# A change to a kernel

A Trainium2 kernel in raw Bass. Each change is traced through the code before it is run; then its result is given, and at the end why.

## The inputs

The reference program's inputs, by name, type and shape:

~~~text
L0_attn_x: float32 [1, 2048, 128]
L0_attn_ln1_w: float32 [128]
L0_attn_mu_r: float32 [128]
L0_attn_mu_k: float32 [128]
L0_attn_mu_v: float32 [128]
L0_attn_mu_w: float32 [128]
L0_attn_mu_g: float32 [128]
L0_attn_Wr: float32 [128, 128]
L0_attn_Wk: float32 [128, 128]
L0_attn_Wv: float32 [128, 128]
L0_attn_Wg: float32 [128, 128]
L0_attn_Wo: float32 [128, 128]
L0_attn_w0: float32 [128]
L0_attn_wA: float32 [128, 64]
L0_attn_wB: float32 [64, 128]
L0_attn_u: float32 [16, 8]
L0_attn_gn_w: float32 [16, 8]
L0_attn_gn_b: float32 [16, 8]
L0_attn_ln2_w: float32 [128]
L0_attn_ffn_w1: float32 [128, 512]
L0_attn_ffn_w2: float32 [512, 128]
L0_ffn_w_switch: float32 [128, 8]
L0_ffn_b_switch: float32 [8]
L0_ffn_w1: float32 [8, 128, 512]
L0_ffn_b1: float32 [8, 512]
L0_ffn_w2: float32 [8, 512, 128]
L0_ffn_b2: float32 [8, 128]
L0_c: float32 [1, 128]
L0_wmod: float32 [128, 768]
L1_attn_in_proj_w: float32 [512, 128]
L1_attn_conv_w: float32 [256, 1, 4]
L1_attn_conv_b: float32 [256]
L1_attn_x_proj_w: float32 [296, 256]
L1_attn_dt_proj_w: float32 [256, 8]
L1_attn_dt_proj_b: float32 [256]
L1_attn_A_log: float32 [256, 16]
L1_attn_D_param: float32 [256]
L1_attn_out_proj_w: float32 [128, 256]
L1_ffn_gate_w: float32 [16, 128]
L1_ffn_expert_bias: float32 [16]
L1_ffn_w_gate: float32 [16, 128, 128]
L1_ffn_w_up: float32 [16, 128, 128]
L1_ffn_w_down: float32 [16, 128, 128]
L1_ffn_shared_gate_w: float32 [128, 128]
L1_ffn_shared_up_w: float32 [128, 128]
L1_ffn_shared_down_w: float32 [128, 128]
L1_c: float32 [1, 128]
L1_wmod: float32 [128, 768]
~~~

## The kernel

This version passes the check below. Parts that the changes do not touch are left out, as marked.

~~~python
from contextlib import ExitStack
import concourse.bass as bass
from concourse import mybir
P = 128
T = 2048
N = 512
NCH = T // N
WD_AT = 38600
ARENA_W = WD_AT + 3 * 17 * P
NT = T // P
H, DK = 16, 8
LORA = 64
F = 512
NF = F // P
E0 = 8
CAP = int(0.5 * T / E0)
EPS_LN, EPS_RMS, EPS_GN = 1e-5, 1e-6, 1e-5
GATE_FLOOR = 0.25
NS = 16
DI = 2
KC = 4
DTR = 8
# ... lines 23 to 25 left out
LAG = 4
# ... lines 27 to 39 left out
GATE_AT = {start + k: (i, k) for i, start in enumerate((34, NQ + 5, NQ + 10, NQ + 22)) for k in range(5)}
TURN_AT = {48: 0, NQ + 11: 1, NQ + 16: 2, NQ + 29: 3}
TURN_BANK = (2, 1, 1, 1)
TAKEN = -2.7182817e38
LAG_E = 2
# ... lines 45 to 55 stand in the diff
CST = {"head_sum": P, "gn_mean": P, "gn_centre": P, "reduce": 2 * 32, "spread": DK * P}
CSTB = {"iota": E0 * CAP, "tri": P, "ones": P, "rank": NT * E0, "seg": NT * E0, "iota_p": E0, "b_switch": NT * E0,
        "w_switch": E0, "b1": E0 * NF, "b2": E0 * P}
WC = {"in": 2 * DI * P, "xp": DI * (DI * P + 3 * 2 * NS + DTR), "dtp": DI * P, "out": DI * P, "gate": E1, "g_bias": NT // NCH * E1}
BC3 = 3 * 2 * NS
XPW = DI * P + 3 * 2 * NS + DTR
WA = {"Wr": P, "Wk": P, "Wv": P, "Wg": P, "Wo": P, "wA": LORA, "wB": P, "w1": F, "w2": F}
def columns(widths):
    at, out = 0, {}
# ... lines 65 to 68 left out
def each_chunk(*steps):
    return [(s, i) for i in range(NCH) for s in steps]
# ... lines 71 to 80 left out
def one(*steps):
    return [(s, 0) for s in steps]
def sequences():
    pe, act, dve, pool = [], [], [], []
    engines = {"pe": pe, "act": act, "dve": dve, "pool": pool}
    def add(to, *parts):
        for part in parts:
            to.extend(part)
# ... lines 89 to 133 left out
    add(act, ln_act, one("r_exp"), [("h_turned", q) for q in range(NCH)], one("ones_r"),
        [("slot_diag", t) for t in range(NT)], [("scale_diag", t) for t in range(NT)], each_chunk("slots"), one("buf0"), [("e_relu", 1)])
    add(dve, ln_dve, one(*R_STEPS), *([("h_turned_lo", i)] + [("onehot", 4 * i + j) for j in range(4)] for i in range(NCH)), one("buf1"),
        [("e_relu", 0)])
# ... lines 138 to 179 stand in the diff
    for q in range(NQ + TURNS + LAG_E):
        i, n = divmod(q, NS)
        m = q - NQ
        mi, e = divmod(m, E1 + 1)
# ... lines 184 to 189 stand in the diff
                pe.append(("g_turn", TURN_AT[q]))
            if m < TURNS:
                pe += [(f"hg{e}", mi), (f"hu{e}", mi)] + ([(f"w{e}", mi)] if e < E1 else [])
        if LAG <= q < NQ + LAG:
            y = (q - LAG) % NS
# ... lines 195 to 204 stand in the diff
            pool.append(("w_lo", SPLIT_AT[q]))
        if q - 1 in TURN_AT:
            act.append(("g_turned", TURN_AT[q - 1]))
        if 0 <= m < TURNS:
            act.append((f"silu{e}", mi))
        if 1 <= m <= TURNS:
            act.append((f"h_hi{(m - 1) % (E1 + 1)}", (m - 1) // (E1 + 1)))
        if q + 1 < NQ:
            dve.append((f"dbu{(q + 1) % NS}", (q + 1) // NS))
# ... lines 214 to 221 stand in the diff
        if q in GATE_AT:
            j, part = GATE_AT[q]
            dve += [(step, j) for step in G_STEPS[part] if step != "g_score" or j < NCH - 1]
# ... lines 225 to 237 left out
def build(nc, X_in, vec_in, core_in, cst_in, wA_in, wmod_in, cstB_in, wB1_in, wB2_in, wC_in, sel_in, eyeb_in, wD_in, out):
# ... lines 239 to 253 left out
    with ctx:
# ... lines 255 to 258 left out
        vec_loaded, core_loaded, wmod_loaded, cst_loaded, wa_loaded, cstb_loaded, wb_loaded, wc_loaded, out_stored = map(
# ... lines 260 to 264 left out
        def upto(step, i=0):
            engine, n = count[step, i]
            return finished[engine], n
        def done(step, i=0):
            engine, n = count[step, i]
            assert order[engine].pop(0) == (step, i), (step, i)
            return finished[engine], 1
# ... lines 272 to 279 left out
        core = sb("core", [P, core_n])
# ... lines 281 to 284 left out
        BC = sb("bc", [96, T], bf16)
        EYEB = sb("eyeb", [P, P], bf16)
        CARRY = sb("carry", [P, DI * NS])
        ABASE = sb("abase", [P, DI * NS])
        with nc.sbuf_tensor("arena", [P, WD_AT], f32) as ARENA:
            pass
        def over_arena(name, at, n, dt):
            assert at + n <= ARENA_W, (name, at + n)
            with nc.sbuf_tensor(f"below_{name}", [P, at], f32), nc.sbuf_tensor(name, [P, n], dt) as t:
                return t[:]
        ps = ctx.enter_context(nc.psum_tensor("ps", [P, 8 * N], f32))
        def col(name):
            k = VEC.index(name)
            return vec[:, k:k + 1]
        def area(at, n):
            return ARENA[:, at:at + n]
# ... lines 301 to 303 left out
        def C(name, part=slice(None)):
            a, w = cst_at[name]
            return cst[part, a:a + w]
        def W(name, part=slice(None)):
            a, w = wa_at[name]
            return wA[part, a:a + w]
        def CB_(name):
            a, w = cb_at[name]
            return cstB[:, a:a + w]
        def WC_(name):
            a, w = wc_at[name]
            return wC[:, a:a + w]
        wd_flat = over_arena("wD", WD_AT, 3 * (E1 + 1) * P, f32r)
        SV = T + 1
        S = area(0, DK * SV).rearrange("p (v t) -> p v t", v=DK)
# ... lines 319 to 322 left out
        at = DK * SV
# ... lines 324 to 337 left out
        cst = area(at + wa_n, cst_n)
        spread_r = over_arena("spread_r", at + wa_n + cst_at["spread"][0], DK * P, f32r)
        assert at + wa_n + cst_n <= WD_AT, at + wa_n + cst_n
# ... lines 341 to 352 stand in the diff
        YB = over_arena("y", WD_AT, 2 * E0 * P, f32r).rearrange("p (s e m) -> p s e m", s=2, e=E0)
        ONES_R = over_arena("ones_r", place_at[1] - 300, P, f32r)
        DG2 = HLN
        at = DK * SV + 7 * T
        BUF = area(at, E0 * CAP)
        HS = area(at + 1024, 2 * N).rearrange("p (s f t) -> p s f t", s=2, f=NF)
# ... lines 359 to 361 left out
        ST = area(0, ST_RING * N).rearrange("p (k t) -> p k t", k=ST_RING)
        te_at, xbp_at, wide_at = 8200, 12296, 16400
        assert te_at + 2 * T <= xbp_at and xbp_at + DI * (T + 3) <= wide_at
# ... lines 365 to 371 stand in the diff
        ring = lambda buf, s: buf.rearrange("p (s t) -> p s t", s=s)
        CBR = ring(area(at, C_RING * N), C_RING)
        DBU = ring(area(at + C_RING * N, DBU_RING * N), DBU_RING)
        assert at + (C_RING + DBU_RING) * N <= WD_AT
        WM = 3 * (E1 + 1)
        whi_at = ST_RING * N
        prc_at = whi_at + WM * P
        raw_at = prc_at + PR_RING * N
# ... lines 380 to 392 stand in the diff
        at = 16400 + 2 * DI * T
        HWP = over_arena("h_parts", at, 8 * N, f32r).rearrange("p (s r t) -> p s r t", s=2, r=4)
        at += DI * T
# ... lines 396 to 400 left out
        CS = [TF[:, i * N + 320:(i + 1) * N].bitcast(bf16).rearrange("p (t r) -> p t r", r=96) for i in range(NCH)]
        hd_bank = lambda i: 2 * (i % 2)
        def ch(buf, i, off=0):
            return buf[:, i * N + off:(i + 1) * N + off]
        def half(h, i, rows=P):
            return ps[0:rows, (4 * h + i) * N:(4 * h + i + 1) * N]
        def bank(b, lo=0, hi=P):
            return ps[lo:hi, b * N:(b + 1) * N]
# ... lines 409 to 417 left out
        def _(sp):
            sp.dma_start(core[:], core_in).then_inc(core_loaded, 16)
            for i in range(NCH):
                sp.dma_start(ch(X, i), ch(X_in, i)).then_inc(x_loaded[i], 16)
                if i == 0:
                    sp.dma_start(vec[:], vec_in).then_inc(vec_loaded, 16)
            sp.dma_start(wmod, wmod_in).then_inc(wmod_loaded, 16)
            sp.dma_start(cst, cst_in).then_inc(cst_loaded, 16)
            sp.dma_start(wA, wA_in).then_inc(wa_loaded, 16)
            sp.dma_start(wC[:], wC_in).then_inc(wc_loaded, 16)
            sp.dma_start(EYEB[:], eyeb_in).then_inc(wc_loaded, 16)
            sp.dma_start(sel[:], sel_in).then_inc(wc_loaded, 16)
            sp.wait_ge(*upto("prod7", NCH - 1))
            sp.wait_ge(*upto("o", NCH - 1))
# ... lines 432 to 438 stand in the diff
                sp.dma_start(raw_part(k), wD_in[:, wd_part(k), :]).then_inc(wd_loaded[k], 16)
            for i in range(NCH):
                sp.wait_ge(*upto("x_out", i))
                sp.dma_start(out[:, i * N:(i + 1) * N], X[:, i * N:(i + 1) * N]).then_inc(out_stored, 16)
            sp.wait_ge(out_stored, 16 * NCH)
        @block.tensor
        def _(pe):
            mm = nc.tensor.matmul
# ... lines 447 to 460 left out
            for layer in range(2):
                for k in range(6):
                    j = 6 * layer + k
                    last = mm(ps[:, 7 * N + j:7 * N + j + 1], wmod[:, layer, k * P:(k + 1) * P],
# ... lines 465 to 551 left out
            def slot_spread():
# ... lines 553 to 557 left out
            for t in range(NT):
# ... lines 559 to 562 left out
                for part in range(2):
                    for j in range(2):
                        last = mm(bank(3 * j), HT[:, part, t * P:(t + 1) * P], OH1[:, t % 2, j * N:(j + 1) * N],
# ... lines 566 to 570 left out
            def e_up(e):
                for f in range(NF):
                    last = mm(bank(6 + e % 2)[:, f * P:(f + 1) * P], w1B[:, e, f * P:(f + 1) * P], BUF[:, e * CAP:(e + 1) * CAP], start=True, stop=True)
# ... lines 574 to 577 left out
            for e in range(E0):
# ... lines 579 to 584 left out
                for f in range(NF):
                    last = mm(o, HS[:, e % 2, f, :], w2B[:, e, f, :], start=False, stop=(f == NF - 1))
# ... lines 587 to 589 left out
                if e < NCH:
# ... lines 591 to 593 left out
                    mm(bank(4 + e % 2), CB_("ones"), ch(DG2, e), start=True, stop=True).then_inc(*done("scale_spread", e))
            pe.wait_ge(*upto("y_lo", E0 - 1))
            def combine(i):
# ... lines 597 to 603 stand in the diff
                pe.wait_ge(*upto("scales", i))
                mm(half(1, i), CORE_("centre"), ch(X, i), start=True, stop=True).then_inc(*done("centreE", i))
            def var_e(i):
                pe.wait_ge(*upto("sqE", i))
                pe.wait_ge(*upto("moe_sum", i))
                mm(half(0, i), CORE_("mean"), ch(TE, i), start=True, stop=True).then_inc(*done("varE", i))
            def in_proj(step, col0, i, bank_read):
                a = wc_at["in"][0] + col0
                for c in range(DI):
                    pe.wait_ge(*upto(bank_read[c], i))
                    mm(half(1 - c, i), wC[:, a + c * P:a + (c + 1) * P], ch(HC, i), start=True, stop=True).then_inc(*done(f"{step}{c}", i))
            def xb(i):
# ... lines 616 to 622 stand in the diff
            combine(2)
            var_e(0)
# ... lines 625 to 627 left out
            pe.wait_ge(wc_loaded, 48)
            xb(0)
            centre_e(2)
            var_e(2)
# ... lines 632 to 666 stand in the diff
                        pe.wait_ge(*upto("g_turned", 0))
                    pe.wait_ge(*upto(f"sc{n}_{c}", i))
                    mm(bank(c + 2 * (i % 2)), CORE_("eye"), PRC[:, (2 * q + c) % PR_RING, :], start=(n == 0), stop=(n == NS - 1)).then_inc(*done(f"y{n}_{c}", i))
            def m_out(i):
                a = wc_at["out"][0]
                for c in range(DI):
                    pe.wait_ge(*upto(f"gated_{c}", i))
                    last = mm(bank(2 * (i % 2)), wC[:, a + c * P:a + (c + 1) * P], ch(U[:, c, :], i), start=(c == 0), stop=(c == DI - 1))
# ... lines 675 to 681 left out
            def g_router(i):
                pe.wait_ge(*upto("modF", i))
                for t in range(NT // NCH):
                    last = mm(bank(2 * (i % 2) + 1)[:, t * E1:(t + 1) * E1], HD[:, (4 * i + t) * P:(4 * i + t + 1) * P], WC_("gate"), start=True, stop=True)
                last.then_inc(*done("g_router", i))
            def g_turn(i):
# ... lines 688 to 695 left out
                for t in range(NT // NCH):
                    last = nc.tensor.transpose(o[:, t * P:(t + 1) * P], CS[i][:, t, :], EYEB[:])
# ... lines 698 to 717 left out
            def expert_turn(m):
# ... lines 719 to 730 left out
                pe.wait_ge(*(expert("hh{}", m - 1) if m else upto(f"st{NS - 1}_0", NCH - 1)))
                product(bank(6), 3 * e + 1, x, None).then_inc(*done(f"hu{e}", i))
                if e < E1:
                    if e == 0:
                        pe.wait_ge(*upto("g_turned", i))
                        pe.wait_ge(*(expert("hw{}", m - 2) if m else upto(f"st{NS - 1}_1", NCH - 1)))
                    else:
# ... lines 738 to 752 stand in the diff
                if m < TURNS:
                    expert_turn(m)
                if m < LAG:
# ... lines 756 to 759 left out
        def _(act):
            A = nc.scalar.activation
# ... lines 762 to 869 left out
            def e_relu(e):
# ... lines 871 to 873 left out
                for f in range(NF):
                    last = A(HS[:, e % 2, f, :], bank(6 + e % 2)[:, f * P:(f + 1) * P], ACT.Relu, bias=expert_b1(e, f))
                last.then_inc(*done("e_relu", e))
            e_relu(1)
            for e in range(E0):
# ... lines 879 to 882 left out
                if e < NCH:
                    act.wait_ge(*upto("scale_spread", e))
                    A(ch(SCB, e), bank(4 + e % 2), ACT.Copy, scale=modcol(0, GB)).then_inc(*done("scales", e))
            def stats_e(i):
                square_of("sqE", half(1, i), TE, ["centreE"], i)
                rsqrt_of("E", 0, TE, col("eps5"), ["varE"], i)
            def xb_copy(i):
# ... lines 890 to 895 stand in the diff
            stats_e(2)
            xb_copy(1)
            stats_e(3)
            a0 = VEC.index("A0_0")
            A(ABASE[:], vec[:, a0:a0 + DI * NS], ACT.Exp).then_inc(*done("a_exp"))
            nc.scalar.preload_act_table_set("silu_and_others")
            def proj_out(i):
# ... lines 903 to 947 stand in the diff
                act.wait_ge(*upto("lnF", i))
                A(ch(TF, i), ch(TF, i), ACT.Exp, scale=-0.5).then_inc(*done("rsF", i))
# ... lines 950 to 961 left out
            def decays(q):
# ... lines 963 to 967 left out
                for c in range(DI):
                    if q:
                        act.wait_ge(*turn(f"st{{}}_{c}", q - 1))
                    if n == 0:
                        act.wait_ge(*upto(f"dtg_{c}", i))
                    A(bank(6 + c), ch(DTG[:, c, :], i), ACT.Exp,
# ... lines 974 to 986 stand in the diff
                    split(SPLIT_AT[q])
                if q - 1 in TURN_AT:
# ... lines 989 to 1010 left out
        def _(dve):
            tt, ts, stt = nc.vector.tensor_tensor, nc.vector.tensor_scalar, nc.vector.scalar_tensor_tensor
# ... lines 1013 to 1172 left out
            dve.wait_ge(*upto("dispatch", NT - 1))
            nc.vector.tensor_copy(BUF[:, N:2 * N], bank(3)).then_inc(*done("buf1"))
            def e_relu(e):
# ... lines 1176 to 1178 left out
                for f in range(NF):
                    last = ts(HS[:, e % 2, f, :], bank(6 + e % 2)[:, f * P:(f + 1) * P], expert_b1(e, f), 0.0, ALU.add, ALU.max)
# ... lines 1181 to 1193 stand in the diff
                    e_relu(e + 2)
                if e < NCH:
                    stt(ch(HB, e), ch(SLB, e), 0.5, ch(HB, e), ALU.is_lt, ALU.mult).then_inc(*done("kept_x", e))
            def moe_sums(i):
                dve.wait_ge(*upto("kept_x", i))
                dve.wait_ge(*upto(f"combine{E0 - 1}", i))
# ... lines 1200 to 1203 left out
            def norm_e(i):
                norm_of("E", 1, HC, TE, 1, CA, SA, i)
            def bc_r1(i):
# ... lines 1207 to 1250 stand in the diff
                if n == 0:
                    dve.wait_ge(*upto("du_1", i))
                if q >= DBU_RING // DI:
# ... lines 1254 to 1353 left out
        def _(pool):
            mul = lambda o, a, b: nc.gpsimd.tensor_tensor(o, a, b, ALU.mult)
# ... lines 1356 to 1371 left out
            for i in range(NCH):
                pool.wait_ge(*upto("gn_affine", i))
                mul(ch(O, i), ch(O, i), ch(G, i)).then_inc(*done("gn_gate", i))
            for i in range(NCH):
                pool.wait_ge(*upto("f_x_hi", i))
                nc.gpsimd.tensor_tensor(ch(f_x_parts[:, 1, :], i), ch(M0, i), ch(f_x_parts[:, 0, :], i).bitcast(f32), ALU.subtract).then_inc(*done("f_x_lo", i))
            for i in range(NCH):
                for f in (0, 2):
                    pool.wait_ge(*upto(f"f_hi{f}", i))
# ... lines 1381 to 1412 stand in the diff
                    mul(ch(U[:, c, :], i), ch(U[:, c, :], i), ch(Z[:, c, :], i)).then_inc(*done(f"gated_{c}", i))
            def times_c(q):
                i, n = divmod(q, NS)
                for c in range(DI):
                    pool.wait_ge(*upto(f"st{n}_{c}", i))
                    pool.wait_ge(*upto(f"c_copy{n}", i))
                    if q >= LAG:
                        pool.wait_ge(*turn(f"y{{}}_{c}", q - LAG))
# ... lines 1421 to 1434 left out
                for k, j in side_steps("pool", q):
                    side[k](j)
            for q in range(NQ):
# ... lines 1438 to 1445 stand in the diff
            for q in range(TURNS):
                i, e = divmod(q, E1 + 1)
# ... lines 1448 to 1451 left out
                nc.gpsimd.tensor_tensor(HWP[:, 1, q % 4, :], (HW if e < E1 else HH)[:, q % 2, :], HWP[:, 0, q % 4, :].bitcast(f32),
                                        ALU.subtract).then_inc(*done(f"h_lo{e}", i))
        assert not any(order.values()), {k: v[:3] for k, v in order.items()}
def kernel(**inputs):
# ... lines 1456 to 1458 left out
    a = {k: np.asarray(v) for k, v in inputs.items()}
    def by_value(w, axis):
        s = w.shape
# ... lines 1462 to 1468 stand in the diff
             w2=L0["ffn_w2"].reshape(NF, P, P).transpose(1, 0, 2).reshape(P, F))
    wA = np.concatenate([w[n] for n in WA], 1)
    wmod = np.stack([a["L0_wmod"], a["L1_wmod"]], 1)
    F0 = {k[7:]: v for k, v in a.items() if k.startswith("L0_ffn_")}
    M = {k[8:]: v for k, v in a.items() if k.startswith("L1_attn_")}
# ... lines 1474 to 1476 left out
    xp = M["x_proj_w"].T.reshape(DI, P, -1)
    dt_c, bc_c, gate_c = xp[:, :, :DTR], xp[:, :, DTR:DTR + 2 * NS], xp[:, :, DTR + 2 * NS:]
    xp = np.concatenate([gate_c, bc_c, bc_c, bc_c, dt_c], 2).transpose(1, 0, 2).reshape(P, -1)
    dtp = np.zeros((P, DI * P), np.float32)
    dtp[BC3:BC3 + DTR] = M["dt_proj_w"].T
    wc = {"in": M["in_proj_w"].T, "xp": xp, "dtp": dtp, "out": M["out_proj_w"].T.reshape(DI, P, P).transpose(1, 0, 2).reshape(P, -1),
          "gate": F1["gate_w"].T, "g_bias": np.broadcast_to(np.tile(F1["expert_bias"], NT // NCH), (P, NT // NCH * E1))}
# ... lines 1484 to 1487 left out
    for c in range(DI):
        part = slice(c * P, (c + 1) * P)
# ... lines 1490 to 1507 left out
    core = np.concatenate([c[n].astype(np.float32) for n in CORE], 1)
# ... lines 1509 to 1511 left out
    c = {"iota": row(1 + np.arange(E0 * CAP)), "tri": np.triu(np.ones((P, P))), "ones": np.ones((P, P)),
         "rank": row(np.tile(E0 - experts, NT)), "seg": row(np.tile(np.arange(NT) > 0, E0)),
         "iota_p": slots, "b_switch": row(np.tile(F0["b_switch"], NT)), "w_switch": F0["w_switch"],
# ... lines 1515 to 1524 left out
    for name, v in arrays.items():
        arrays[name] = v = np.ascontiguousarray(v)
        aps.append(nc.dram_tensor(f"in_{name}", v.shape, mybir.dt.from_np(v.dtype), kind="ExternalInput").ap())
# ... lines 1528 to 1531 left out
~~~

## The check

Each version is built for the chip and then run in the instruction-level simulator with its race detector on. The run must end, and the outputs must be finite and agree with the reference within bounds. A version can fail by a data race, a semaphore race, a deadlock, NaN or inf, wrong values, a read of memory that it has not written, or a refusal by the build. The simulator fills memory that was never written with NaN and refuses most reads of bytes that still belong to an earlier tile.

## Change 1, to the kernel above

~~~diff
--- before.py
+++ after.py
@@ -45,11 +45,15 @@
 WD_PARTS, WD_STEP = 9, 6
 SPLIT_AT = {18 + 4 * k: k for k in range(WD_PARTS)}
 CARRY_TURNS = 2
-DU_AT = {2: 1, 6: 2, 10: 3}
+GATE_PE = {0: [("gate0", 1)], 1: [("gate1", 1)], 2: [("gate0", 2)], 3: [("gate1", 2)],
+           4: [("gate0a", 3)], 5: [("gate0", 3)], 6: [("gate1a", 3)], 7: [("gate1", 3)]}
+GATE_ACT = {1: (0, 1), 2: (1, 1), 3: (0, 2), 4: (1, 2), 6: (0, 3), 8: (1, 3)}
+STEP_POOL = {4: ("dtg_0", 1), 6: ("dtg_1", 1), 8: ("du_0", 1), 10: ("du_1", 1), 12: ("dtg_0", 2), 14: ("dtg_1", 2), 16: ("du_0", 2), 20: ("du_1", 2),
+             24: ("dtg_0", 3), 28: ("dtg_1", 3), 32: ("du_0", 3), 36: ("du_1", 3)}
 C_RING, DBU_RING, PR_RING, ST_RING = 4, 6, 2 * LAG, 8
 ROUTE_SCALE = 2.826
 VEC = ["ln1_w", "mu_r", "mu_k", "mu_v", "mu_w", "mu_g", "w0", "u", "gn_w", "gn_b", "ln2_w",
-       "c0", "c1", "eps5", "eps6",
+       "c0", "c1", "eps5", "eps6", "two",
        "dt_b0", "dt_b1", "D0", "D1", "cb0", "cb1"] + [f"cw{c}_{j}" for c in range(DI) for j in range(KC)] + \
     [f"A{c}_{n}" for c in range(DI) for n in range(NS)]
 CORE = {"centre": P, "mean": P, "eye": P}
@@ -138,42 +142,27 @@
     for e in range(E0):
         pe += [("e_down", e)] + ([("e_up", e + 2)] if e + 2 < E0 else []) + ([("scale_spread", e)] if e < NCH else [])
         act += [("y_hi", e)] + ([("e_relu", e + 2)] if e + 2 < E0 and e % 2 else []) + ([("scales", e)] if e < NCH else [])
-        dve += [(f"place{(2 * e + j) % E0}", (2 * e + j) // E0) for j in range(2)] + \
+        dve += [(f"place{(3 * e + j) % E0}", (3 * e + j) // E0) for j in range(3)] + \
             [("y_lo", e)] + ([("e_relu", e + 2)] if e + 2 < E0 and e % 2 == 0 else []) + ([("kept_x", e)] if e < NCH else [])
     combine = lambda i: [(f"combine{e}", i) for e in range(E0)]
     places = lambda i: [(f"place{e}", i) for e in range(E0)]
     xb, z = (lambda i: [("xb0", i), ("xb1", i)]), (lambda i: [("z0", i), ("z1", i)])
     sums = lambda i: [("moe_sum", i), ("moe_scaled", i)]
     norm_e = lambda i: [("normE", i), ("modE", i)]
-    conv = lambda c, i: [(f"conv{c}_{j}", i) for j in range(KC)]
-    ln_rs, xb_copy = (lambda i: [("lnE", i), ("rsE", i)]), (lambda i: [("xb0_copy", i), ("xb1_copy", i)])
+    conv = lambda c, i: ([("xb1_scaled", i)] if c else []) + [(f"conv{c}_{j}", i) for j in range(KC - 1)]
+    ln_rs, xb_copy = (lambda i: [("lnE", i), ("rsE", i)]), (lambda i: [("xb0_copy", i), ("xb0_scaled", i), ("xb1_copy", i)])
+    u, z_silu, dt = (lambda i: [("u0", i), ("u1", i)]), (lambda i: [("z0_silu", i), ("z1_silu", i)]), (lambda i: [("dt0", i), ("dt1", i)])
+    raw, sp = (lambda i: [("bc_hi", i), ("dt_raw_copy", i)]), (lambda i: [("sp_0", i), ("sp_1", i)])
     add(pe, combine(0), combine(1), [("centreE", 0)], combine(2), [("varE", 0), ("centreE", 1)], combine(3), [("varE", 1)], xb(0),
-        [("centreE", 2), ("varE", 2)], xb(1), [("centreE", 3), ("varE", 3)], z(0), xb(2), z(1), xb(3))
-    add(act, [("sqE", 0)], ln_rs(0), [("sqE", 1)], ln_rs(1), xb_copy(0), [("sqE", 2)], ln_rs(2), xb_copy(1), [("sqE", 3)], ln_rs(3), one("a_exp"))
-    add(dve, sums(0), places(2), one("xb_zero"), sums(1), places(3), norm_e(0), sums(2), sums(3), norm_e(1), conv(0, 0), norm_e(2), conv(1, 0), norm_e(3))
-    add(pool, [(s, 0) for s in ("xp_hi", "xp_lo")], each_chunk("x_moe"))
-    for i in range(NCH + 1):
-        if i < NCH:
-            act += [("u0", i), ("z0_silu", i), ("u1", i), ("z1_silu", i)]
-            pool += [(f"{s}{c}", i) for c in range(DI) for s in ("u_hi", "u_lo")]
-            pe += [("bc", i), ("gate0", i)]
-            if i < 2:
-                pe += z(i + 2)
-                act += xb_copy(i + 2)
-            if i + 1 < NCH:
-                dve += conv(0, i + 1)
-        if i:
-            act += [(s, i - 1) for s in ("bc_hi", "dt_raw_copy", "gate0_tanh", "bc_mid", "gate1_tanh")]
-            dve.append(("bc_r1", i - 1))
-            pool.append(("bc_lo", i - 1))
-        if i + 1 < NCH:
-            dve += conv(1, i + 1)
-        if i < NCH:
-            pe += [("gate1", i), ("dt0", i), ("dt1", i)]
-    act += [(f"sp_{c}", i) for i in range(NCH) for c in range(DI)]
-    add(dve, one("a_neg", "st_zero"), [(f"dtg_{c}", i) for i in range(NCH) for c in range(DI)])
-    pool += [("du_0", 0), ("du_1", 0)]
-    dve += [("dbu0", 0)]
+        [("centreE", 2), ("varE", 2)], xb(1), [("centreE", 3), ("varE", 3)], xb(2), z(0), xb(3),
+        [("bc", 0), ("gate0", 0)], z(1), [("gate1", 0), ("bc", 1)], dt(0), z(2), dt(1), [("bc", 2)], z(3), dt(2), [("bc", 3)], dt(3))
+    add(act, [("sqE", 0)], ln_rs(0), [("sqE", 1)], ln_rs(1), xb_copy(0), [("sqE", 2)], ln_rs(2), xb_copy(1), [("sqE", 3)], ln_rs(3), one("a_exp"),
+        xb_copy(2), u(0), xb_copy(3), z_silu(0), raw(0), [("gate0_tanh", 0)], u(1), [("bc_mid", 0)], z_silu(1), [("gate1_tanh", 0)], raw(1),
+        u(2), z_silu(2), [("bc_mid", 1)], raw(2), u(3), z_silu(3), sp(0), [("bc_mid", 2)], raw(3), sp(1), sp(2), sp(3), [("bc_mid", 3)])
+    add(dve, sums(0), places(3), one("xb_zero"), sums(1), norm_e(0), sums(2), norm_e(1), sums(3), conv(0, 0), norm_e(2), conv(1, 0), norm_e(3),
+        conv(0, 1), conv(1, 1), conv(0, 2), [("bc_r1", 0)], conv(1, 2), [("bc_r1", 1)], conv(0, 3), conv(1, 3), one("a_neg", "st_zero"), [("bc_r1", 2), ("bc_r1", 3)],
+        [("dtg_0", 0), ("dtg_1", 0), ("dbu0", 0)])
+    add(pool, each_chunk("x_moe"), [("bc_lo", 0), ("bc_lo", 1), ("bc_lo", 2), ("du_0", 0), ("du_1", 0), ("bc_lo", 3)])
     def side_add(engine, q):
         for k, j in side_steps(engine, q):
             engines[engine].extend((step, j) for step in side_names(engine, k, j))
@@ -184,6 +173,8 @@
         if q < NQ:
             act += [(f"c_copy{n}", i), (f"dec{n}_0", i), (f"dec{n}_1", i)]
             pe += [(f"b{n}", i), (f"c{n}", i)]
+            if q < LAG:
+                pe += GATE_PE[q]
         else:
             side_add("pe", q)
             if q in TURN_AT:
@@ -195,10 +186,15 @@
             pe += [(f"y{y}_0", (q - LAG) // NS), (f"y{y}_1", (q - LAG) // NS)]
         if m >= LAG_E:
             pe.append((f"hd{(m - LAG_E) % (E1 + 1)}", (m - LAG_E) // (E1 + 1)))
+        if LAG <= q and q in GATE_PE:
+            pe += GATE_PE[q]
         if q < NQ:
             side_add("pe", q)
             if q in TURN_AT:
                 pe.append(("g_turn", TURN_AT[q]))
+        if q in GATE_ACT:
+            c, j = GATE_ACT[q]
+            act += [(f"gate{c}_tanh", j), (f"gate{c}_two", j)]
         side_add("act", q)
         if q in SPLIT_AT:
             act.append(("w_hi", SPLIT_AT[q]))
@@ -214,8 +210,8 @@
         if q < NQ:
             dve += [(f"st{n}_0", i), (f"st{n}_1", i)]
             pool += [(f"sc{n}_0", i), (f"sc{n}_1", i)]
-            if q in DU_AT:
-                pool += [("du_0", DU_AT[q]), ("du_1", DU_AT[q])]
+            if q in STEP_POOL:
+                pool.append(STEP_POOL[q])
             if n % CARRY_TURNS == CARRY_TURNS - 1:
                 pool.append((f"carry{n // CARRY_TURNS}", i))
         side_add("dve", q)
@@ -341,12 +337,13 @@
         wmod = area(4 * 2052, 2 * 6 * P).rearrange("p (l k) -> p l k", l=2)
         cstB = area(0, cb_n)
         assert cb_n <= 2780
-        place_at = (4100, WD_AT - E0 * N - 104)
+        place_at = (4100, WD_AT - E0 * N - 104, DK * SV + 3 * T)
         PTS = [over_arena(f"place{k}", at_k, E0 * N, f32r).rearrange("p (e t) -> p e t", e=E0) for k, at_k in enumerate(place_at)]
         WB = area(8200, 8192)
         w1B = WB[:, 0:4096].rearrange("p (e f) -> p e f", e=E0)
         w2B = WB[:, 4096:8192].rearrange("p (e f m) -> p e f m", e=E0, f=NF)
         TB, HB, SLB, SCB = DEC, V, M2, K
+        place_of = lambda i: PTS[(0, 1, 2, 0)[i]]
         DG = over_arena("slot_diags", DK * SV + 3 * T, T, f32r)
         HT = over_arena("h_turned", WD_AT, 2 * T, f32r).rearrange("p (s t) -> p s t", s=2)
         OH1 = over_arena("onehot", WD_AT + 2 * T, T, f32r).rearrange("p (s c) -> p s c", s=2)
@@ -365,7 +362,6 @@
         TE = area(te_at, T)
         HC = area(te_at + T, T)
         XBP = area(xbp_at, DI * (T + 3)).rearrange("p (c t) -> p c t", c=DI)
-        CV = area(0, DI * T).rearrange("p (c t) -> p c t", c=DI)
         at = wide_at
         U, Z, DTG, DU = (area(at + j * DI * T, DI * T).rearrange("p (c t) -> p c t", c=DI) for j in range(4))
         at += 4 * DI * T
@@ -380,13 +376,11 @@
         assert raw_at + 2 * WD_STEP * P <= wide_at
         PRC = ring(area(prc_at, PR_RING * N), PR_RING)
         WRAW = ring(area(raw_at, 2 * WD_STEP * P), 2)
-        u_parts = [over_arena(f"u_parts{k}", at_, DI * T, f32r).rearrange("p (c t) -> p c t", c=DI)
-                   for k, at_ in enumerate((wide_at + 3 * DI * T, DI * T))]
-        xp_at = WD_AT + 2 * T + 4
-        xp_parts = over_arena("xp_parts", xp_at, 2 * DI * XPW, f32r).rearrange("p (s k) -> p s k", s=2)
-        R1 = area(at, T)
-        DRAW = area(at + T, T)
-        SPR = area(DI * T, DI * T).rearrange("p (c t) -> p c t", c=DI)
+        R1 = area(place_at[0], T)
+        DRAW = area(place_at[0] + T, T)
+        SPR0 = area(te_at, DI * N).rearrange("p (c t) -> p c t", c=DI)
+        def step_size(c, i):
+            return SPR0[:, c, :] if i == 0 else ch(DU[:, c, :], i)
         HD, TF = Z[:, 0, :], Z[:, 1, :]
         x_parts = over_arena("x_parts", wide_at, 2 * T, f32r).rearrange("p (s t) -> p s t", s=2)
         w_parts = [w.rearrange("p (k m) -> p k m", k=WM) for w in (over_arena("w_hi", whi_at, WM * P, f32r), wd_flat)]
@@ -432,7 +426,7 @@
             sp.dma_start(cstB, cstB_in).then_inc(cstb_loaded, 16)
             sp.dma_start(w1B, wB1_in).then_inc(wb_loaded, 16)
             sp.dma_start(w2B, wB2_in).then_inc(wb_loaded, 16)
-            sp.wait_ge(*upto(f"conv1_{KC - 1}", NCH - 1))
+            sp.wait_ge(*upto(f"conv1_{KC - 2}", NCH - 1))
             for k in range(WD_PARTS):
                 if k >= 2:
                     sp.wait_ge(*upto("w_lo", k - 2))
@@ -597,7 +591,7 @@
                 for e in range(E0):
                     pe.wait_ge(*upto(f"place{e}", i))
                     for part in range(2):
-                        last = mm(half(0, i), YB[:, part, e, :], PTS[i % 2][:, e, :], start=(e == 0 and part == 0), stop=(e == E0 - 1 and part == 1))
+                        last = mm(half(0, i), YB[:, part, e, :], place_of(i)[:, e, :], start=(e == 0 and part == 0), stop=(e == E0 - 1 and part == 1))
                     last.then_inc(*done(f"combine{e}", i))
             def centre_e(i):
                 pe.wait_ge(*upto("x_moe", i))
@@ -616,7 +610,7 @@
                 pe.wait_ge(*upto("modE", i))
                 in_proj("xb", 0, i, ("normE", "lnE"))
             def z(i):
-                in_proj("z", DI * P, i, ("xb0_copy", "xb1_copy"))
+                in_proj("z", DI * P, i, ("u0", "u1"))
             combine(0)
             combine(1)
             centre_e(0)
@@ -632,35 +626,53 @@
             xb(1)
             centre_e(3)
             var_e(3)
+            xb(2)
             z(0)
-            xb(2)
-            z(1)
             xb(3)
-            def x_proj(step, h, i, col0, rows, waits):
-                for w in waits:
-                    pe.wait_ge(*upto(w, i))
-                for c in range(DI):
+            def x_proj(out, i, col0, rows, cs=range(DI)):
+                for c in cs:
                     b = c * XPW + col0
-                    for k, (wp, up) in enumerate(((0, 0), (1, 0), (0, 1))):
-                        pe.wait_ge(*upto(("u_hi", "u_lo")[up] + str(c), i))
-                        last = mm(half(h, i, rows), xp_parts[:, wp, b:b + rows], ch(u_parts[up][:, c, :], i),
-                                  start=(c == 0 and k == 0), stop=(c == DI - 1 and k == 2))
-                last.then_inc(*done(step, i))
-            pe.wait_ge(*upto("xp_lo"))
-            for i in range(NCH):
-                x_proj("bc", 1, i, DI * P, BC3 + DTR, ["z0_silu"])
-                x_proj("gate0", 0, i, 0, P, ["z1_silu"])
-                if i < 2:
-                    z(i + 2)
-                x_proj("gate1", 1, i, P, P, ["dt_raw_copy", "bc_r1"])
+                    last = mm(out, WC_("xp")[:, b:b + rows], ch(U[:, c, :], i), start=(c == 0), stop=(c == DI - 1))
+                return last
+            def bc(i):
+                pe.wait_ge(*upto("z0_silu", i))
+                x_proj(half(1, i, BC3 + DTR), i, DI * P, BC3 + DTR).then_inc(*done("bc", i))
+            def dt(i):
                 a = wc_at["dtp"][0]
-                for c, w in enumerate(("gate0_tanh", "gate1_tanh")):
-                    pe.wait_ge(*upto(w, i))
+                pe.wait_ge(*upto("dt_raw_copy", i))
+                for c, w in enumerate((["z1_silu"], ["bc_r1"]) if i else (["gate0_tanh"], ["gate1_tanh"])):
+                    for name in w:
+                        pe.wait_ge(*upto(name, i))
                     mm(half(c, i), wC[BC3:BC3 + DTR, a + c * P:a + (c + 1) * P], ch(DRAW, i)[BC3:BC3 + DTR],
                        start=True, stop=True).then_inc(*done(f"dt{c}", i))
+            bc(0)
+            pe.wait_ge(*upto("z1_silu", 0))
+            x_proj(half(0, 0), 0, 0, P).then_inc(*done("gate0", 0))
+            z(1)
+            pe.wait_ge(*upto("dt_raw_copy", 0))
+            pe.wait_ge(*upto("bc_r1", 0))
+            x_proj(half(1, 0), 0, P, P).then_inc(*done("gate1", 0))
+            bc(1)
+            dt(0)
+            z(2)
+            dt(1)
+            bc(2)
+            z(3)
+            dt(2)
+            bc(3)
+            dt(3)
+            def gates(q):
+                for step, i in GATE_PE.get(q, ()):
+                    c = int(step[4])
+                    cs = range(DI) if i < NCH - 1 else range(1) if step[-1] == "a" else range(1, DI)
+                    if 0 in cs and i > 1:
+                        pe.wait_ge(*upto(f"gate{c}_tanh", i - 1))
+                    x_proj(bank(2 + c), i, c * P, P, cs).then_inc(*done(step, i))
             def y_sum(q):
                 i, n = divmod(q, NS)
                 for c in range(DI):
+                    if n == 0 and i == 1:
+                        pe.wait_ge(*upto(f"gate{c}_tanh", NCH - 1))
                     if n == 0 and i >= 2:
                         pe.wait_ge(*upto("g_act", i - 2))
                     if n == 0 and i == 3:
@@ -738,15 +750,17 @@
                         pe.wait_ge(*expert("hw{}", m - 1))
                     mm(bank(7), sel[:, e, :], BC[:, i * N:(i + 1) * N], start=True, stop=True).then_inc(*done(f"w{e}", i))
             pe.wait_ge(*upto("sp_1", NCH - 1))
-            pe.wait_ge(*upto("bc_lo", NCH - 1))
             for q in range(NQ):
                 i, n = divmod(q, NS)
+                if n == 0:
+                    pe.wait_ge(*upto("bc_lo", i))
                 for kind, b, last_use, row in ("b", 4, "dbu{}", n), ("c", 5, "c_copy{}", NS + n):
                     if q:
                         pe.wait_ge(*turn(last_use, q - 1))
                     mm(bank(b), sel[:, row, :], BC[:, i * N:(i + 1) * N], start=True, stop=True).then_inc(*done(f"{kind}{n}", i))
                 if q >= LAG:
                     y_sum(q - LAG)
+                gates(q)
                 side_work(q)
             for m in range(TURNS + LAG_E):
                 side_work(NQ + m)
@@ -890,6 +904,8 @@
                 for c in range(DI):
                     act.wait_ge(*upto(f"xb{c}", i))
                     A(XBP[:, c, i * N + 3:(i + 1) * N + 3], half(1 - c, i), ACT.Copy).then_inc(*done(f"xb{c}_copy", i))
+                    if c == 0:
+                        A(half(1, i), half(1, i), ACT.Identity, scale=col(f"cw0_{KC - 1}"), bias=col("cb0")).then_inc(*done("xb0_scaled", i))
             stats_e(0)
             stats_e(1)
             xb_copy(0)
@@ -903,45 +919,58 @@
                 act.wait_ge(*upto("bc", i))
                 A(ch(BC, i), half(1, i, BC3), ACT.Copy).then_inc(*done("bc_hi", i))
                 A(ch(DRAW, i)[BC3:BC3 + DTR], ps[BC3:BC3 + DTR, (4 + i) * N:(5 + i) * N], ACT.Copy).then_inc(*done("dt_raw_copy", i))
-            def u(c, i):
-                act.wait_ge(*upto(f"conv{c}_{KC - 1}", i))
-                A(ch(U[:, c, :], i), ch(CV[:, c, :], i), ACT.Silu).then_inc(*done(f"u{c}", i))
-            def z_silu(c, i):
-                act.wait_ge(*upto(f"z{c}", i))
-                A(ch(Z[:, c, :], i), half(1 - c, i), ACT.Silu).then_inc(*done(f"z{c}_silu", i))
+            def u(i):
+                for c in range(DI):
+                    act.wait_ge(*upto(f"conv{c}_{KC - 2}", i))
+                    A(ch(U[:, c, :], i), half(1 - c, i), ACT.Silu).then_inc(*done(f"u{c}", i))
+            def z_silu(i):
+                for c in range(DI):
+                    act.wait_ge(*upto(f"z{c}", i))
+                    A(ch(Z[:, c, :], i), half(1 - c, i), ACT.Silu).then_inc(*done(f"z{c}_silu", i))
             def bc_mid(i):
                 act.wait_ge(*upto("bc_r1", i))
                 A(ch(BC, i)[0:64], ch(R1, i)[0:64], ACT.Copy).then_inc(*done("bc_mid", i))
-            def gate0_tanh(i):
-                act.wait_ge(*upto("gate0", i))
-                A(ch(DTG[:, 0, :], i), half(0, i), ACT.Tanh, scale=0.5).then_inc(*done("gate0_tanh", i))
-            def gate1_tanh(i):
-                act.wait_ge(*upto("gate1", i))
-                A(ch(DTG[:, 1, :], i), half(1, i), ACT.Tanh, scale=0.5).then_inc(*done("gate1_tanh", i))
-            for i in range(NCH + 1):
-                if i < NCH:
-                    u(0, i)
-                    z_silu(0, i)
-                    u(1, i)
-                    z_silu(1, i)
-                    if i < 2:
-                        xb_copy(i + 2)
+            def gate_tanh(c, i):
+                act.wait_ge(*upto(f"gate{c}", i))
+                A(ch(DTG[:, c, :], i), half(c, 0) if i == 0 else bank(2 + c), ACT.Tanh, scale=0.5).then_inc(*done(f"gate{c}_tanh", i))
                 if i:
-                    proj_out(i - 1)
-                    gate0_tanh(i - 1)
-                    bc_mid(i - 1)
-                    gate1_tanh(i - 1)
-            nc.scalar.preload_act_table_set("softplus")
-            for i in range(NCH):
+                    act.wait_ge(*upto(f"gate{c}_tanh", i))
+                    A(ch(DTG[:, c, :], i), ch(DTG[:, c, :], i), ACT.Identity, bias=col("two")).then_inc(*done(f"gate{c}_two", i))
+            def softplus(i):
                 for c in range(DI):
                     act.wait_ge(*upto(f"dt{c}", i))
-                    A(ch(SPR[:, c, :], i), half(c, i), ACT.Softplus, bias=col(f"dt_b{c}")).then_inc(*done(f"sp_{c}", i))
-            nc.scalar.preload_act_table_set("natural_log_exp_and_others")
+                    A(step_size(c, i), half(c, i), ACT.Softplus, bias=col(f"dt_b{c}")).then_inc(*done(f"sp_{c}", i))
+            xb_copy(2)
+            u(0)
+            xb_copy(3)
+            z_silu(0)
+            proj_out(0)
+            gate_tanh(0, 0)
+            u(1)
+            bc_mid(0)
+            z_silu(1)
+            gate_tanh(1, 0)
+            proj_out(1)
+            u(2)
+            z_silu(2)
+            bc_mid(1)
+            proj_out(2)
+            u(3)
+            z_silu(3)
+            nc.scalar.preload_act_table_set("softplus")
+            softplus(0)
+            bc_mid(2)
+            proj_out(3)
+            softplus(1)
+            softplus(2)
+            softplus(3)
+            nc.scalar.preload_act_table_set("exp_and_others")
+            bc_mid(3)
             def sq_f(i):
                 act.wait_ge(*upto("centreF", i))
                 A(ch(TF, i), bank(2 * (i % 2) + 1), ACT.Square).then_inc(*done("sqF", i))
             def rs_f(i):
-                if i == NCH - 1:
+                if i in (0, NCH - 1):
                     nc.scalar.preload_act_table_set("natural_log_exp_and_others")
                 act.wait_ge(*upto("varF", i))
                 A(ch(TF, i), bank(2 * (i % 2)), ACT.Ln, bias=col("eps5")).then_inc(*done("lnF", i))
@@ -974,13 +1003,13 @@
                       scale=ABASE[:, c * NS + n:c * NS + n + 1]).then_inc(*done(f"dec{n}_{c}", i))
             def split(k):
                 act.wait_ge(wd_loaded[k], 16)
-                if k == 0:
-                    act.wait_ge(*upto("du_1", NCH - 1))
                 A(w_parts[0][:, wd_part(k), :], raw_part(k), ACT.Copy).then_inc(*done("w_hi", k))
             def turned(i):
                 act.wait_ge(*upto("g_turn", i))
                 A(ch(BC, i), bank(TURN_BANK[i], 0, 96).bitcast(bf16)[:, 0:N], ACT.Copy).then_inc(*done("g_turned", i))
             def side_work(q):
+                if q in GATE_ACT:
+                    gate_tanh(*GATE_ACT[q])
                 for k, j in side_steps("act", q):
                     side[k](j)
                 if q in SPLIT_AT:
@@ -1181,13 +1210,15 @@
                 last.then_inc(*done("e_relu", e))
             def place(e, i):
                 dve.wait_ge(*upto("slots", i))
-                if i >= 2:
-                    dve.wait_ge(*upto(f"combine{e}", i - 2))
-                ts(PTS[i % 2][:, e, :], ch(SLB, i), CB_("iota_p")[:, e:e + 1], None, ALU.is_equal).then_inc(*done(f"place{e}", i))
+                if i == NCH - 1:
+                    dve.wait_ge(*upto(f"combine{e}", 0))
+                ts(place_of(i)[:, e, :], ch(SLB, i), CB_("iota_p")[:, e:e + 1], None, ALU.is_equal).then_inc(*done(f"place{e}", i))
             e_relu(0)
             for e in range(E0):
-                for j in range(2):
-                    place((2 * e + j) % E0, (2 * e + j) // E0)
+                for j in range(3):
+                    if e == 0 and j == 0:
+                        dve.wait_ge(*upto("slot_spread", NCH - 1))
+                    place((3 * e + j) % E0, (3 * e + j) // E0)
                 dve.wait_ge(*upto("y_hi", e))
                 tt(YB[:, 1, e, :], bank(2 + e % 2)[:, 0:P], YB[:, 0, e, :].bitcast(f32), ALU.subtract).then_inc(*done("y_lo", e))
                 if e + 2 < E0 and e % 2 == 0:
@@ -1207,44 +1238,45 @@
                 dve.wait_ge(*upto("bc_hi", i))
                 tt(ch(R1, i)[0:BC3], half(1, i, BC3), ch(BC, i), ALU.subtract).then_inc(*done("bc_r1", i))
             def conv(c, i):
-                dve.wait_ge(*upto(f"xb{c}_copy", i))
-                for j in range(KC):
-                    src = XBP[:, c, i * N + j:(i + 1) * N + j]
-                    if j == 0:
-                        ts(ch(CV[:, c, :], i), src, col(f"cw{c}_0"), col(f"cb{c}"), ALU.mult, ALU.add).then_inc(*done(f"conv{c}_0", i))
-                    else:
+                if c:
+                    dve.wait_ge(*upto("xb1_copy", i))
+                    ts(half(0, i), half(0, i), col(f"cw1_{KC - 1}"), col("cb1"), ALU.mult, ALU.add).then_inc(*done("xb1_scaled", i))
+                dve.wait_ge(*upto(f"xb{c}_scaled", i))
+                for j in range(KC - 1):
+                    if j:
                         dve.wait_ge(*upto(f"conv{c}_{j - 1}", i))
-                        stt(ch(CV[:, c, :], i), src, col(f"cw{c}_{j}"), ch(CV[:, c, :], i), ALU.mult, ALU.add).then_inc(*done(f"conv{c}_{j}", i))
+                    stt(half(1 - c, i), XBP[:, c, i * N + j:(i + 1) * N + j], col(f"cw{c}_{j}"), half(1 - c, i),
+                        ALU.mult, ALU.add).then_inc(*done(f"conv{c}_{j}", i))
             moe_sums(0)
             for e in range(E0):
-                place(e, 2)
+                place(e, 3)
             nc.vector.memset(XBP[:, :, 0:3], 0.0).then_inc(*done("xb_zero"))
             dve.wait_ge(*upto("xb_zero"))
             moe_sums(1)
-            for e in range(E0):
-                place(e, 3)
             norm_e(0)
             moe_sums(2)
+            norm_e(1)
             moe_sums(3)
-            norm_e(1)
             conv(0, 0)
             norm_e(2)
             conv(1, 0)
             norm_e(3)
-            for i in range(NCH + 1):
-                if i + 1 < NCH:
-                    conv(0, i + 1)
-                if i:
-                    bc_r1(i - 1)
-                if i + 1 < NCH:
-                    conv(1, i + 1)
+            conv(0, 1)
+            conv(1, 1)
+            conv(0, 2)
+            bc_r1(0)
+            conv(1, 2)
+            bc_r1(1)
+            conv(0, 3)
+            conv(1, 3)
             dve.wait_ge(*upto("a_exp"))
             ts(ABASE[:], ABASE[:], -0.5, None, ALU.mult).then_inc(*done("a_neg"))
             nc.vector.memset(CARRY[:], 0.0).then_inc(*done("st_zero"))
-            for i in range(NCH):
-                for c in range(DI):
-                    dve.wait_ge(*upto(f"sp_{c}", i))
-                    stt(ch(DTG[:, c, :], i), ch(DTG[:, c, :], i), 2.0, ch(SPR[:, c, :], i), ALU.add, ALU.mult).then_inc(*done(f"dtg_{c}", i))
+            bc_r1(2)
+            bc_r1(3)
+            for c in range(DI):
+                dve.wait_ge(*upto(f"sp_{c}", 0))
+                stt(ch(DTG[:, c, :], 0), ch(DTG[:, c, :], 0), 2.0, step_size(c, 0), ALU.add, ALU.mult).then_inc(*done(f"dtg_{c}", 0))
             def dbu(q):
                 i, n = divmod(q, NS)
                 dve.wait_ge(*upto(f"b{n}", i))
@@ -1381,32 +1413,25 @@
                     if i:
                         pool.wait_ge(*upto(f"down{f}", i - 1))
                     nc.gpsimd.tensor_tensor(f_parts[1][:, f, :], GEL[:, f, :], f_parts[0][:, f, :].bitcast(f32), ALU.subtract).then_inc(*done(f"f_lo{f}", i))
-            xp = WC_("xp")
-            pool.wait_ge(wc_loaded, 48)
-            pool.wait_ge(*upto("dispatch", NT - 1))
-            nc.gpsimd.tensor_scalar(xp_parts[:, 0, :], xp, 1.0, None, ALU.mult).then_inc(*done("xp_hi"))
-            pool.wait_ge(*upto("xp_hi"))
-            nc.gpsimd.tensor_tensor(xp_parts[:, 1, :], xp, xp_parts[:, 0, :].bitcast(f32), ALU.subtract).then_inc(*done("xp_lo"))
             for i in range(NCH):
                 pool.wait_ge(*upto("moe_scaled", i))
                 nc.gpsimd.tensor_tensor(ch(X, i), ch(HB, i), ch(X, i), ALU.add).then_inc(*done("x_moe", i))
-            def u_parted(c, i):
-                pool.wait_ge(*upto(f"u{c}", i))
-                nc.gpsimd.tensor_scalar(ch(u_parts[0][:, c, :], i), ch(U[:, c, :], i), 1.0, None, ALU.mult).then_inc(*done(f"u_hi{c}", i))
-                pool.wait_ge(*upto(f"u_hi{c}", i))
-                nc.gpsimd.tensor_tensor(ch(u_parts[1][:, c, :], i), ch(U[:, c, :], i), ch(u_parts[0][:, c, :], i).bitcast(f32), ALU.subtract).then_inc(*done(f"u_lo{c}", i))
-            for i in range(NCH + 1):
-                if i < NCH:
-                    u_parted(0, i)
-                    u_parted(1, i)
+            def bc_lo(i):
+                pool.wait_ge(*upto("bc_mid", i))
+                nc.gpsimd.tensor_tensor(ch(BC, i)[0:32], ch(R1, i)[0:32], ch(BC, i)[0:32], ALU.subtract).then_inc(*done("bc_lo", i))
+            def dtg(c, i):
+                pool.wait_ge(*upto(f"gate{c}_two", i))
+                mul(ch(DTG[:, c, :], i), ch(DTG[:, c, :], i), step_size(c, i)).then_inc(*done(f"dtg_{c}", i))
+            def du(c, i):
+                pool.wait_ge(*upto(f"sp_{c}", i))
                 if i:
-                    pool.wait_ge(*upto("bc_mid", i - 1))
-                    nc.gpsimd.tensor_tensor(ch(BC, i - 1)[0:32], ch(R1, i - 1)[0:32], ch(BC, i - 1)[0:32], ALU.subtract).then_inc(*done("bc_lo", i - 1))
-            def du(i):
-                for c in range(DI):
-                    pool.wait_ge(*upto(f"sp_{c}", i))
-                    mul(ch(DU[:, c, :], i), ch(U[:, c, :], i), ch(SPR[:, c, :], i)).then_inc(*done(f"du_{c}", i))
-            du(0)
+                    pool.wait_ge(*upto(f"dtg_{c}", i))
+                mul(ch(DU[:, c, :], i), ch(U[:, c, :], i), step_size(c, i)).then_inc(*done(f"du_{c}", i))
+            for i in range(NCH - 1):
+                bc_lo(i)
+            for c in range(DI):
+                du(c, 0)
+            bc_lo(NCH - 1)
             def gated(i):
                 for c in range(DI):
                     pool.wait_ge(*upto(f"skip_{c}", i))
@@ -1438,8 +1463,9 @@
                 if q in SPLIT_AT:
                     split(SPLIT_AT[q])
                 times_c(q)
-                if q in DU_AT:
-                    du(DU_AT[q])
+                if q in STEP_POOL:
+                    name, i = STEP_POOL[q]
+                    (dtg if name.startswith("dtg") else du)(int(name[-1]), i)
                 if q % CARRY_TURNS == CARRY_TURNS - 1:
                     carry(q)
                 side_work(q)
@@ -1462,7 +1488,7 @@
         return np.moveaxis(w.reshape(s[:axis] + (H, DK) + s[axis + 1:]), axis, axis + 1).reshape(s)
     L0 = {k[8:]: v for k, v in a.items() if k.startswith("L0_attn_")}
     vecs = dict(L0, u=L0["u"].reshape(-1), gn_w=by_value(L0["gn_w"].reshape(-1), 0), gn_b=by_value(L0["gn_b"].reshape(-1), 0),
-                c0=a["L0_c"][0], c1=a["L1_c"][0], eps5=np.full(P, 1e-5, np.float32), eps6=np.full(P, 1e-6, np.float32))
+                c0=a["L0_c"][0], c1=a["L1_c"][0], eps5=np.full(P, 1e-5, np.float32), eps6=np.full(P, 1e-6, np.float32), two=np.full(P, 2, np.float32))
     x = np.ascontiguousarray(L0["x"][0].T)
     w = dict(L0, Wv=by_value(L0["Wv"], 1), Wg=by_value(L0["Wg"], 1), Wo=by_value(L0["Wo"], 0),
              wB=np.concatenate([L0["wB"], L0["wB"]]), w1=L0["ffn_w1"],
~~~

### Trace

1. Hunks in order.
- Schedule tables `GATE_PE`, `GATE_ACT`, `STEP_POOL` replace `DU_AT`; `VEC` gains "two".
- `sequences()` is reordered: places go 3 per expert, `xp_*`/`u_hi`/`u_lo` are gone, and gates of chunks 1-3 move into the scan.
- `place_at` gains a third buffer and `place_of` picks (0,1,2,0).
- `CV`, `u_parts`, `xp_parts`, `SPR` go. `R1`/`DRAW` move to 4100, `SPR0` to 8200, and `step_size` uses `DU` for i>0.
- The sync queue waits `conv1_2`. PE gets fp32 `x_proj`, new bank waits, gates in banks 2 and 3, and a per-chunk `bc_lo` wait.
- ACT gets `xb0_scaled`, `gate_two`, a new order and new table preloads; `split` loses its `du_1` wait.
- DVE convolves in PSUM. Pool takes `dtg`/`du` of later chunks.

2. Do three placement buffers collide? Buffer 0 is 4100..8196, buffer 1 is 34400..38496, buffer 2 is 8·2049+3·2048 = 22536..26632. Chunk 3 reuses buffer 0, and `dve.wait_ge(*upto(f"combine{e}", 0))` covers that. Buffer 2 lies on `DG` (22536..24584), read by slot_spread; `dve.wait_ge(*upto("slot_spread", NCH - 1))` precedes every place. Its second half, 24584..26632, is one of the T-wide buffers whose names stand in left-out lines, so its liveness cannot be checked. Loop: e=0 gives 0,1,2; e=5 gives 15,16,17, of which 16 is the first of chunk 2; e=7 ends at 23. The list agrees.

3. Is the MoE tail free of a cycle? PE runs combine0, combine1, centreE0, combine2, varE0, centreE1, combine3, varE1, xb0. DVE runs sums0, place3, sums1, normE0, sums2, normE1, sums3. combine3 needs place3, which needs combine0 only. varE0 precedes combine3 and needs moe_sum0, already past. normE1 needs varE1, after combine3. sums3 needs combine3. No wait points backwards.

4. Conv in PSUM. xb0 goes to `half(1,i)`, bank 4+i; xb1 to `half(0,i)`, bank i. ACT copies xb0 to XBP, then scales the bank in place with cw0_3 and cb0. DVE waits `xb{c}_scaled`. For c=1 DVE waits `xb1_copy`, scales, then waits its own `xb1_scaled`. Taps j=0..2 read XBP at i·N+j. For i=0 columns 0..2 are zeros from `xb_zero`, which DVE waits; the others come from earlier copies on ACT. Each `stt` has one PSUM input and one SBUF input, with fp32 output: the Trainium skill's PSUM page allows VectorE one tensor input from PSUM and a 4-byte write. Each tap waits on the preceding one. The bias enters once and tap 3 is the in-bank value, so the sum is the same convolution.

5. Who next writes those banks? `u` reads them after `conv{c}_2`; z waits `("u0","u1")` per bank. bc overwrites `half(1,i)` after z0_silu, which follows u1 on ACT, so U is complete. gate0 of chunk 0 waits z1_silu; gate1 of chunk 0 waits dt_raw_copy and bc_r1, both readers of that bank. dt for i=0 waits gate0_tanh and gate1_tanh; for i>0 it waits z1_silu and bc_r1. Every overwrite has its reader's wait.

6. Trace the middle for deadlock. ACT: xb_copy2, u0, xb_copy3, z_silu0. PE: xb2, z0, xb3, bc0, gate0, z1, gate1, bc1. z0 needs u0, which needs xb_copy2 from the earlier xb2. gate1(0) needs bc_r1(0), which DVE issues after conv(0,2); that needs xb0_scaled(2), already issued. z1 needs u1, after gate0_tanh0, whose matmul precedes z1. dt0 needs gate1_tanh0; ACT's raw1 needs bc1, issued before dt0. dt1 needs bc_r1(1), after conv(1,2). u3 needs conv(1,3), after bc_r1(1). dt2 needs bc_r1(2), which needs raw2, from bc2. bc3 follows dt2; bc_mid2 precedes raw3 and needs only bc_r1(2). sp0..sp3 follow dt. The code order equals the lists on PE, ACT, DVE and Pool.

7. Gates in the scan. Banks 2 and 3 held dt0(2), dt0(3); PE waits `sp_1` of chunk 3 first. q=0 gate0(1), q=1 gate1(1); ACT reads at q=1, 2. q=2 gate0(2) waits gate0_tanh(1), q=3 gate1(2) waits gate1_tanh(1). q=4 gate0a(3) has start and no stop, after gate0_tanh(2) from q=3; q=5 adds c=1. q=6 and 7 repeat in bank 3 after the tanh of q=4. ACT reads at 6 and 8. Nothing else printed writes banks 2 and 3 meanwhile: y of chunk 0 uses banks 0 and 1. y of chunk 1 starts at q=20 and waits `gate{c}_tanh` of chunk 3. Does ACT at q=1 stall PE at q=2? ACT needs c1, issued at PE q=1, and st0, which needs b0: no cycle.

8. Step sizes. For i>0 softplus writes DU chunk i. Pool's dtg waits gate_two, later on ACT than sp, then multiplies DTG by DU; du waits sp and dtg before overwriting DU in place. Chunk 1: dtg at q=4, 6; du at 8, 10; first use is dec16 and dbu16 (issued at DVE q=15). Chunk 3: dtg 24, 28, du 32, 36, used near 47. In time. Chunk 0 uses SPR0 with separate DU output, so DVE's dtg and Pool's du only both read it. ACT's `decays` waits dtg at n==0; ABASE's a_neg precedes chunk 0's dtg on DVE.

9. The removed wait in `split(0)`. w_hi is 4096..10624 and overlaps R1 (4100..6148), DRAW and SPR0 (8200..9224). The last Pool reader of R1 is bc_lo(3). At q=18 ACT has waited st17; DVE had passed dbu16, which waits du_1(1), a Pool step at q=10 and so after bc_lo(3) and du(0). The read is ordered through Pool, DVE, ACT. DRAW's reader is PE dt3, whose result ACT itself consumed. Chunk 0's dtg on DVE precedes st17. The order holds without the old wait.

10. New homes before writing. R1 and DRAW lie over place buffer 0, last read by combine3; bc_r1 and dt_raw_copy wait on bc, issued after combine3, and the Trainium skill's TensorE page says matmuls complete in program order. SPR0 lies over TE chunks 0 and 1, read by normE0 and normE1, before conv on DVE, which ACT waited for. PRC (10624..14720) over HC and XBP: Pool's first write waits st0, whose DVE chain waited sp_(0), after z_silu3, after the last z; conv also precedes st0. WRAW (14720..16256) over XBP c=1 waits `conv1_2` of chunk 3, its last reader. Z and DTG over place buffer 2 come after combine2.

11. BC and weights. PE waits `bc_lo(i)` at n==0 of each chunk, which covers bc_mid and bc_hi. WC is covered by `pe.wait_ge(wc_loaded, 48)`; fp32 operands on both sides replace the split product. "two" is in both VEC and vecs. ACT tables: silu with tanh and copies, then softplus, then exp set with tanh and exp; rs_f(0), after the last gate tanh by its place in the scan, loads the ln set, which has exp.

12. Weighing: no fault found. The riskiest new access is w_hi over R1 without the du wait, closed by `dve.wait_ge(*upto("du_1", i))` at dbu16. Unresolved is only the upper half of place buffer 2. The forecast is a pass.

Verdict before the run: it passes the check (chance of passing: 84 in 100).

### Result

The version passed the check. It also gave the right result on a Trainium2 chip.

## Why change 1 passed

A near version failed with a data race:

~~~text
RaceCondition: Single-core race (core 0)
WRITE(arena) without proper synchronization with prior op READ(arena) which is Pool instruction #70, but this WRITE is only synchronized with Pool instructions through #69.
Prior Instruction I-6499 :  PL TensorTensor wait:S[act_done]>=260 out=[dt.bfloat16@bc_set+1536:[[2048, 32], [1, 512]]] in=[dt.float32@arena_set+34320:[[38600, 32], [1, 512]], dt.bfloat16@bc_set+1536:[[2048, 32], [1, 512]]] op=AluOpType.subtract  update:S[pool_done]++1
[cut]
~~~

From that version to this one:

~~~diff
--- before.py
+++ after.py
@@ -377,6 +377,6 @@
         PRC = ring(area(prc_at, PR_RING * N), PR_RING)
         WRAW = ring(area(raw_at, 2 * WD_STEP * P), 2)
-        R1 = area(at, T)
-        DRAW = area(at + T, T)
+        R1 = area(place_at[0], T)
+        DRAW = area(place_at[0] + T, T)
         SPR0 = area(te_at, DI * N).rearrange("p (c t) -> p c t", c=DI)
         def step_size(c, i):
~~~

The weak place is scratch `R1`, which Pool reads last in `bc_lo(3)`. That step is issued after `du(c, 0)`, and in the first turns of the scan no printed wait covers it: at each chunk's start PE waits only `bc_lo` of that chunk, and of Pool's steps `dbu0` waits only `du_1` of chunk 0. From q=4 `y_sum` waits `sc0_0`, a later Pool step.

The near version had `R1 = area(at, T)` with `at` = 16400 + 4·2·2048 = 32784, the start of `CBR`. Chunk 3 of `R1` is 32784 + 3·512 = 34320, the message's offset, which is also slot 3 of the four-slot ring. The unnamed writer is likely `c_copy3` on ACT. It knew Pool only through #69, likely `du_1` of chunk 0, while the read was #70.

`R1 = area(place_at[0], T)` puts the scratch at 4100..6148. The first printed writer there after the read is `w_hi` (4096..10624), from q=18. By then `decays` has waited `st17`. DVE passed `dbu16` before that, and its `dve.wait_ge(*upto("du_1", i))` names `du_1` of chunk 1, a Pool step at q=10, behind `bc_lo(3)` on Pool.

The rule comes from the message: a write must be synchronized with another engine's last prior read of the same bytes. Engine counts and waits in the code supply the order.

The trace in hindsight. The forecast was right. Step 9 decided it: it asked what orders `w_hi` after the last read of `R1` once the `du_1` wait in `split` was gone, and closed it through Pool, DVE and ACT. Recounted: place buffers at 4100, 34400 and 22536; `w_hi` 4096..10624; `PRC` to 14720; `WRAW` to 16256; `SPR0` 8200..9224; y of chunk 1 from q=20. Step 2 left the upper half of place buffer 2 (24584..26632) open on left-out lines; the passing run settles that no race was found there. Step 11's table-set contents rest partly on names rather than printed lists. The trace did not mention the rings at `at`, where the near version failed.

To carry over. When scratch is moved and a wait removed, list each later writer of its new bytes and find a wait that covers the last read, including a reader queued after the step that others wait for. Here `bc_lo(3)` follows `du_1` of chunk 0, so a wait on that step does not cover it; a wait on a later Pool step does, such as `du_1` of chunk 1 at `dbu16` or `dtg_1` of chunk 1 in `decays`.
